# A change to a kernel

A Trainium2 kernel in raw Bass. Each change is traced through the code before it is run; then its result is given, and at the end why.

## The inputs

From the reference program:

~~~python
kernel_name = 'mk_adj_ffn_d1_adj_r2_f9a23a'
~~~

The reference program's inputs, by name, type and shape:

~~~text
x: float32 [64, 128, 128]
adj: int32 [128, 128]
L0_gnn_W: float32 [4, 128, 32]
L0_gnn_a: float32 [4, 64]
L0_ffn_Wr: float32 [128, 8]
L0_ffn_br: float32 [8]
L0_ffn_W1: float32 [8, 128, 256]
L0_ffn_b1: float32 [8, 256]
L0_ffn_W2: float32 [8, 256, 128]
L0_ffn_b2: float32 [8, 128]
L0_ffn_gamma: float32 [128]
L0_ffn_beta: float32 [128]
~~~

## The kernel

This version passes the check below. Parts that the changes do not touch are left out, as marked.

~~~python
from contextlib import ExitStack
import concourse.bass as bass
from concourse import mybir
F32 = mybir.dt.float32
BF16 = mybir.dt.bfloat16
U32 = mybir.dt.uint32
I32 = mybir.dt.int32
ALU = mybir.AluOpType
ACT = mybir.ActivationFunctionType
AX = mybir.AxisListType
P = 128
HEADS, HS = 4, 32
COLS = HS + 2
WHC = HEADS * COLS
PARTS = 3
GRP = 4
EPS = 1e-5
ALPHA = 0.2
MASK = -float(2 ** 53)
R_EI, R_HOT, R_EJ, R_MAX = 0, PARTS, PARTS + PARTS * HEADS, 2 * PARTS + PARTS * HEADS
def gat_moe_kernel(nc, x, adj, gat_w, gat_a, wr, br, w1, b1, w2, b2, gamma, beta,
                   ident_c, select_c, onehot_c, ej_dram, em_dram, id_dram, tw_dram, out):
    NB = x.shape[0]
    E, _, FF = w1.shape
    FC = FF // P
    GROUPS = NB // GRP
    HALF = NB // 2
    HCOLS = HALF * HEADS
    CAP = float(-(-NB * P * 5 // (4 * E)))
    SLOTW = FF + FC
    with ExitStack() as ctx:
        def sb(name, shape, dt=F32):
            return ctx.enter_context(nc.sbuf_tensor(name, shape, dt))
        def sem(name):
            return ctx.enter_context(nc.semaphore(name))
        X = sb("X", [P, NB * P])
        WH = sb("WH", [P, NB * WHC])
        ROWS = sb("ROWS", [P, NB * 512], BF16)
        LX = sb("LX", [P, NB * P], BF16)
        ident = sb("ident", [P, P])
        identb = sb("identb", [P, P], BF16)
        ident4 = sb("ident4", [P, 512], BF16)
        mask4 = sb("mask4", [P, 512], BF16)
        selects = sb("selects", [P, 3 * P], BF16)
        sel_ej, sel_max, sel_b2 = (selects[:, P * n:P * n + P] for n in range(3))
        wx = sb("wx", [P, WHC])
        stats = sb("stats", [P, 2, GRP * 6])
        mv = sb("mv", [P, 2, GRP * 2])
        rstd = sb("rstd", [P, 2, GRP])
        mv2 = sb("mv2", [P, NB * 2])
        rstd2 = sb("rstd2", [P, NB])
        neg_half = sb("neg_half", [P, GRP])
        slot_a = sb("slot_a", [P, 2, 512])
        slot_b = sb("slot_b", [P, 2, 512])
        mx = sb("mx", [P, NB * HEADS])
        parts = sb("parts", [P, 2 * PARTS, P], BF16)
# ... lines 57 to 66 left out
        zs = sb("zs", [P, 2, 512])
        zsum = sb("zsum", [P, NB])
        onehotf, selectf = lre[:, 0, :], lre[:, 1, 0:3 * P]
        abc, wa = dif[:, 0, 0:2 * P], dif[:, 1, 0:2 * P]
        onehot = prb[:, 0, 0:256].bitcast(BF16)
        adji, maskf = hexp[:, 0, 0:P].bitcast(I32), hexp[:, 1, 0:P]
        table_at = 0
        def table(words, rows=NB * 3 // 4):
# ... lines 75 to 93 left out
        ones = sb("ones", [P, P])
        ids = sb("ids", [1, 2 * NB], U32)
        wtok = sb("wtok", [P, 2 * NB])
        PS = ctx.enter_context(nc.psum_tensor("PS", [P, 8, 512], F32))
        ld_x = [sem("ld_x0"), sem("ld_x1")]
        ld_c, ld_adj, ld_w, ld_f = sem("ld_c"), sem("ld_adj"), sem("ld_w"), sem("ld_f")
        setup_done = sem("setup_done")
        zeroed, hot_cast, hot_laid = sem("zeroed"), sem("hot_cast"), sem("hot_laid")
        consts, chain, wx_ready, ones_set = sem("consts"), sem("chain"), sem("wx_ready"), sem("ones_set")
        b1_turned, b1_laid = sem("b1_turned"), sem("b1_laid")
        b2_parts, b2_zero, b2_laid = sem("b2_parts"), sem("b2_zero"), sem("b2_laid")
        a_stats, a_mv, a_rstd = sem("a_stats"), sem("a_mv"), sem("a_rstd")
        a_xn, a_xnT, a_xT, a_wh, a_kept = sem("a_xn"), sem("a_xnT"), sem("a_xT"), sem("a_wh"), sem("a_kept")
        s_parts, s_turned, s_kept = sem("s_parts"), sem("s_turned"), sem("s_kept")
        ej_out, ej_rows, em_out, em_rows = sem("ej_out"), sem("ej_rows"), sem("em_out"), sem("em_rows")
        t_ps, t_mx = sem("t_ps"), sem("t_mx")
        x_ps, x_mp, x_l, x_d, x_p, x_av = (sem(f"x_{n}") for n in ("ps", "mp", "l", "d", "p", "av"))
        x_rec, x_hn, x_hm, x_he, x_el, x_x1 = (sem(f"x_{n}") for n in ("rec", "hn", "hm", "he", "el", "x1"))
        x_st, x_mv, x_kmv, x_keep, x_rs, x_z, x_zt, x_ze, x_zm = (
            sem(f"x_{n}") for n in ("st", "mv", "kmv", "keep", "rs", "z", "zt", "ze", "zm"))
        r_mm, r_sub, r_exp, r_top, r_dram, r_load = (sem(f"r_{n}") for n in ("mm", "sub", "exp", "top", "dram", "load"))
        f_w, f_h, f_g, f_p, f_z, f_r1, f_r, f_st = (
            sem(f"f_{n}") for n in ("w", "h", "g", "p", "z", "r1", "r", "st"))
        f_mv, f_rs, f_y, f_xb, f_o = (sem(f"f_{n}") for n in ("mv", "rs", "y", "xb", "o"))
        stored = [sem("stored0"), sem("stored1")]
        ln_x = X[:, :]
        def wait(eng, s, n):
            if isinstance(n, int) and n <= 0:
                return
            eng.wait_ge(s, n)
        def wait_apart(eng, s, n):
            if not isinstance(n, int):
                eng.reg_alu(counts[eng], n - 1, 1, ALU.add)
                n = counts[eng]
                eng.wait_ge(setup_done, 1)
                eng.wait_ge(setup_done, 1)
            wait(eng, s, n)
        def groups(eng, step, lo, hi, peel, drain):
            for n in range(lo, lo + peel):
                step(n, n % 2)
            with eng.Fori((lo + peel) // 2, hi // 2) as i:
                for q in range(2):
                    step(i * 2 + q, q)
            for n in range(hi, hi + drain):
                step(n, n % 2)
        def due(n, lo=0, hi=GROUPS):
            return not isinstance(n, int) or lo <= n < hi
        def at(n, width, count=1):
            return bass.ds(n * width, width * count)
        def batches(tile, b, count=GRP):
            return tile[:, at(b, P, count)]
# ... lines 145 to 149 left out
        def y_of(q, k, j):
            return PS[:, 4 + 2 * q + k // 2, ((k % 2) * 2 + j) * P:((k % 2) * 2 + j + 1) * P]
        def hid(k):
            return prb[:, k, :] if k < 2 else hexp[:, k - 2, :]
# ... lines 154 to 157 left out
        block = ctx.enter_context(nc.Block())
        @block.sync
        def _(sp):
            for c in range(2):
                b = c * HALF
                sp.dma_start(ln_x[:, b * P:(b + HALF) * P].rearrange("p (b f) -> p b f", f=P),
                             x[b:b + HALF].rearrange("b p f -> p b f")).then_inc(ld_x[c], 16)
                if c == 0:
                    sp.dma_start(wx[:, :].rearrange("p (h c) -> p h c", c=COLS)[:, :, 0:HS],
                                 gat_w.rearrange("h f d -> f h d")).then_inc(ld_w, 16)
                    sp.dma_start(abc[:, :], gat_a.rearrange("h d -> (h d)").partition_broadcast(P)).then_inc(ld_w, 16)
                    sp.dma_start(ident[:, :], ident_c).then_inc(ld_c, 16)
                    sp.dma_start(selectf[:, :], select_c).then_inc(ld_c, 16)
                    sp.dma_start(onehotf[:, :], onehot_c).then_inc(ld_c, 16)
                    sp.dma_start(adji[:, :], adj).then_inc(ld_adj, 16)
            sp.wait_ge(hot_cast, 1)
            sp.wait_ge(zeroed, 2)
            hot = onehot[R_HOT:R_EJ, :].unsqueeze(1).to_broadcast([R_EJ - R_HOT, NB, 512])
            sp.dma_start(ROWS[R_HOT:R_EJ, :].rearrange("p (b c) -> p b c", c=512), hot).then_inc(hot_laid, 16)
            for c in range(2):
                rows = slice(c * HCOLS, (c + 1) * HCOLS)
                sp.wait_ge(s_kept, c + 1)
                sp.dma_start(ej_dram[:, rows, :].rearrange("p r t -> r p t"), partsT[:, 0:PARTS, :]).then_inc(ej_out, 16)
                sp.wait_ge(ej_out, 16 * (c + 1))
                sp.dma_start(ROWS[R_EJ:R_MAX, c * HALF * 512:(c + 1) * HALF * 512],
                             ej_dram[:, rows, :].rearrange("p r t -> p (r t)")).then_inc(ej_rows, 16)
                for p in range(PARTS):
                    r0 = R_HOT + HEADS * p
                    sp.dma_start(LX[r0:r0 + HEADS, c * HALF * P:(c + 1) * HALF * P].rearrange("h (b t) -> h b t", t=P),
                                 ej_dram[p, rows, :].rearrange("(b h) t -> h b t", h=HEADS)).then_inc(ej_rows, 16)
            for c in range(2):
                rows = slice(c * HCOLS, (c + 1) * HCOLS)
                cols = slice(c * HALF * 512, (c + 1) * HALF * 512)
# ... lines 191 to 193 left out
                for k, r0 in ((0, R_EI), (1, R_MAX)):
                    sp.dma_start(ROWS[r0:r0 + PARTS, cols],
                                 em_dram[PARTS * k:PARTS * k + PARTS, rows, :].rearrange("p r t -> p (r t)")
                                 ).then_inc(em_rows, 16)
            sp.wait_ge(x_mp, NB * 3 // 4)
            sp.dma_start(b2f[:, :], b2.rearrange("e d -> (e d)").partition_broadcast(1)).then_inc(ld_f, 16)
            sp.dma_start(b1rows[:, :], b1.rearrange("e (c p) -> (e c) p", p=P)).then_inc(ld_f, 16)
            sp.dma_start(wrt[:, :], wr).then_inc(ld_f, 16)
# ... lines 202 to 226 left out
        def _(pool):
            as3 = lambda v: v.rearrange("p (b f) -> p b f", f=P)
            def inverse_std(n, q, done):
                nc.gpsimd.tensor_scalar(rstd[:, q, :], mv[:, q, 1:2 * GRP:2], EPS, None, ALU.add).then_inc(done, 1)
                wait(pool, done, 2 * n + 1)
                nc.gpsimd.tensor_tensor(rstd[:, q, :], rstd[:, q, :], neg_half[:, :], ALU.pow).then_inc(done, 1)
            def normalise(n, dst, mean, inv, done):
                wide = lambda v: v.unsqueeze(2).to_broadcast([P, GRP, P])
                nc.gpsimd.tensor_tensor(as3(dst), as3(batches(X, n * GRP)), wide(mean), ALU.subtract).then_inc(done, 1)
                wait_apart(pool, done, 2 * n + 1)
                nc.gpsimd.tensor_tensor(as3(dst), as3(dst), wide(inv), ALU.mult).then_inc(done, 1)
            rows32 = ROWS[:, :].bitcast(U32)
            nc.gpsimd.memset(neg_half[:, :], -0.5).then_inc(setup_done, 1)
            pool.wait_ge(setup_done, 1)
            nc.gpsimd.memset(rows32[:, NB * 128:], 0).then_inc(zeroed, 1)
            def a_step(n, q):
                wait_apart(pool, a_mv, GRP * (n + 1))
                inverse_std(n, q, a_rstd)
                wait(pool, a_rstd, 2 * (n + 1))
                wait_apart(pool, a_xnT, n - 1)
                normalise(n, slot_a[:, q, :], mv[:, q, 0:2 * GRP:2], rstd[:, q, :], a_xn)
            groups(pool, a_step, 0, GROUPS, 2, 0)
            def x_step(n, q):
                if due(n - 2):
                    g = n - 2
                    wait_apart(pool, x_el, g + 1)
                    nc.gpsimd.tensor_tensor(batches(X, g * GRP), batches(X, g * GRP), elu[:, q, :],
                                            ALU.add).then_inc(x_x1, 1)
                    wait_apart(pool, x_mv, GRP * (g + 1))
                    inverse_std(g, q, x_rs)
                    wait(pool, x_rs, 2 * (g + 1))
                    wait_apart(pool, x_zt, g - 1)
                    normalise(g, zs[:, q, :], mv[:, q, 0:2 * GRP:2], rstd[:, q, :], x_z)
                    nc.gpsimd.tensor_copy(rstd2[:, at(g, GRP)], rstd[:, q, :]).then_inc(x_keep, 1)
# ... lines 261 to 277 left out
        def _(dve):
            linked = [0]
            def link(ins):
                linked[0] += 1
                ins.then_inc(chain, 1)
                dve.wait_ge(chain, linked[0])
            rows32 = ROWS[:, :].bitcast(U32)
            nc.vector.memset(LX[:, :].bitcast(U32), 0).then_inc(ones_set, 1)
            dve.wait_ge(ones_set, 1)
            nc.vector.memset(LX[0:PARTS, :], 1.0).then_inc(ones_set, 1)
            nc.vector.memset(rows32[:, 0:NB * 128], 0).then_inc(zeroed, 1)
            nc.vector.memset(ones[:, :], 1.0).then_inc(ones_set, 1)
            dve.wait_ge(ld_c, 48)
            nc.vector.tensor_copy(identb[:, :], ident[:, :]).then_inc(consts, 1)
            nc.vector.tensor_copy(ident4[:, :].rearrange("p (r c) -> p r c", c=P),
# ... lines 293 to 307 left out
            def group_stats(n, q, source, done, done_mv, read, used, uses):
                wait(dve, read, GRP * (n - 1))
                for k in range(GRP):
                    nc.vector.bn_stats(stats[:, q, 6 * k:6 * k + 6], source(k)).then_inc(done, 1)
                wait(dve, done, GRP * (n + 1))
                wait_apart(dve, used, uses)
                for k in range(GRP):
                    nc.vector.bn_aggr(mv[:, q, 2 * k:2 * k + 2], stats[:, q, 6 * k:6 * k + 6]).then_inc(done_mv, 1)
            def a_step(n, q):
                if isinstance(n, int) and n == 0:
                    dve.wait_ge(ld_x[0], 16)
                    dve.wait_ge(ld_x[1], 16)
                group_stats(n, q, lambda k: batches(X, n * GRP + k, 1), a_stats, a_mv, a_mv, a_xn, 2 * (n - 1))
            groups(dve, a_step, 0, GROUPS, 2, 0)
            def split(values, first):
                v3 = lambda v: v.rearrange("p (n o) -> p n o", o=1)
                link(nc.vector.tensor_copy(v3(parts[:, first, :]), values))
                link(nc.vector.tensor_tensor(v3(res1[:, :]), values, v3(parts[:, first, :]), ALU.subtract))
                link(nc.vector.tensor_copy(parts[:, first + 1, :], res1[:, :]))
                nc.vector.tensor_tensor(parts[:, first + 2, :], res1[:, :], parts[:, first + 1, :],
                                        ALU.subtract).then_inc(s_parts, 1)
            for c in range(2):
                dve.wait_ge(a_kept, GROUPS * (c + 1))
                if c:
                    dve.wait_ge(s_turned, c)
# ... lines 333 to 337 left out
                nc.vector.tensor_copy(partsT[:, 0:PARTS, :].rearrange("p a b -> p (a b)"),
                                      PS[:, 7, 0:PARTS * P // 2].bitcast(BF16)).then_inc(s_kept, 1)
                link(nc.vector.memset(ej, 1.0))
            def t_step(n, q):
                for k in range(GRP):
                    b = n * GRP + k
                    wait(dve, t_ps, b + 1)
                    nc.vector.tensor_reduce(mx[:, at(b, HEADS)], PS[:, k, :].rearrange("p (h j) -> p h j", j=P),
                                            AX.X, ALU.max).then_inc(t_mx, 1)
            groups(dve, t_step, 0, GROUPS, 2, 0)
            for c in range(2):
                dve.wait_ge(t_mx, NB)
                dve.wait_ge(s_turned, 2 + c)
                s3 = lambda v: v.rearrange("p (n o) -> p n o", o=1)
                mc = mx[:, c * HCOLS:(c + 1) * HCOLS]
# ... lines 353 to 355 left out
                link(nc.vector.scalar_tensor_tensor(lr, top, 1 / ALPHA, top, ALU.mult, ALU.max))
                link(nc.vector.scalar_tensor_tensor(rmax, mc, MASK / 2, lr, ALU.is_ge, ALU.mult))
                link(nc.vector.tensor_scalar(low, mc, MASK / 2, -MASK, ALU.is_lt, ALU.mult))
                link(nc.vector.tensor_tensor(s3(eir), s3(low), ei, ALU.add))
                split(s3(eir), 0)
                dve.wait_ge(s_parts, 2 + 2 * c + 1)
                split(s3(rmax), PARTS)
                dve.wait_ge(s_turned, 2 + c + 1)
                dve.wait_ge(ej_out if c == 0 else em_out, 32 if c == 0 else 16)
                nc.vector.tensor_copy(partsT[:, :, :].rearrange("p a b -> p (a b)"),
                                      PS[:, 7, 0:PARTS * P].bitcast(BF16)).then_inc(s_kept, 1)
            def pair(u, half, g, q):
                bank = 4 + half
                avp = PS[:, bank, 0:2 * HEADS * (HS + 1)].rearrange("p (n c) -> p n c", c=HS + 1)
                wait(dve, x_av, 2 * u + 2)
                if not isinstance(u, int) or u >= 2:
                    wait(dve, x_hn, u - 1)
                nc.vector.reciprocal(rec[:, half, :].rearrange("p (n o) -> p n o", o=1), avp[:, :, HS:HS + 1]).then_inc(x_rec, 1)
                wait(dve, x_rec, u + 1)
                if half == 0:
                    wait(dve, x_el, g - 1)
                nc.vector.tensor_tensor(
                    slot_a[:, q, half * 256:half * 256 + 256].rearrange("p (n d) -> p n d", d=HS), avp[:, :, 0:HS],
                    rec[:, half, :].unsqueeze(2).to_broadcast([P, 2 * HEADS, HS]), ALU.mult).then_inc(x_hn, 1)
            def x_step(n, q):
                for k in range(GRP):
                    b = n * GRP + k
                    if due(n):
                        wait(dve, x_l, b + 1)
                        wait(dve, x_mp, b + 1)
                        wait(dve, x_p, b - 1)
                        nc.vector.tensor_tensor(dif[:, k % 2, :], lre[:, k % 2, :], PS[:, 2 + k % 2, :],
                                                ALU.add).then_inc(x_d, 1)
                    if k == 0 and due(n - 1):
                        pair(2 * n - 2, 0, n - 1, 1 - q)
                    if k == 0 and due(n - 2):
                        g = n - 2
                        wait(dve, x_he, g + 1)
                        wait(dve, x_x1, g - 1)
                        nc.vector.scalar_tensor_tensor(elu[:, q, :], hexp[:, q, :], -1.0, slot_a[:, q, :],
                                                       ALU.add, ALU.max).then_inc(x_el, 1)
                    if k == 1 and due(n - 4):
                        g = n - 4
                        wait(dve, x_ze, g + 1)
                        zt = WH[:, at(g, GRP * WHC)].rearrange("p (b c) -> p b c", c=WHC)[:, :, 0:P]
                        nc.vector.tensor_reduce(zsum[:, at(g, GRP)], zt, AX.X, ALU.add).then_inc(x_zm, 1)
                    if k == 2 and due(n - 1):
                        pair(2 * n - 1, 1, n - 1, 1 - q)
                        wait(dve, x_hn, 2 * n)
                        wait(dve, x_he, n - 2)
                        nc.vector.tensor_scalar(slot_b[:, 1 - q, :], slot_a[:, 1 - q, :], 0.0, None,
                                                ALU.min).then_inc(x_hm, 1)
                    if k == 3 and due(n - 2):
                        g = n - 2
                        wait(dve, x_x1, g + 1)
                        group_stats(g, q, lambda j: batches(X, g * GRP + j, 1), x_st, x_mv, x_mv, x_keep, g - 1)
                        wait(dve, x_mv, GRP * (g + 1))
                        nc.vector.tensor_copy(mv2[:, at(g, 2 * GRP)], mv[:, q, :]).then_inc(x_kmv, 1)
# ... lines 414 to 498 left out
            groups(dve, f_step, 0, GROUPS, 4, 2)
        @block.scalar
        def _(act):
            nc.scalar.preload_act_table(ACT.Exp)
            def a_step(n, q):
                if due(n):
                    wait(act, a_xnT, n + 1)
                    wait(act, a_wh, n - 1)
                    nc.scalar.activation(slot_b[:, q, :], PS[:, q, :], ACT.Identity).then_inc(a_xT, 1)
                if due(n - 1):
                    g, r = n - 1, 1 - q
                    wait(act, a_wh, g + 1)
                    for j in range(2):
                        nc.scalar.activation(WH[:, at(g * 2 + j, 2 * WHC)], PS[:, 2 + 2 * r + j, 0:2 * WHC],
                                             ACT.Identity).then_inc(a_kept, 1)
            groups(act, a_step, 0, GROUPS, 2, 1)
            def x_step(n, q):
                for k in range(GRP):
                    b = n * GRP + k
                    if due(n):
                        wait(act, x_ps, b + 1)
                        wait(act, x_d, b - 1)
                        nc.scalar.activation(lre[:, k % 2, :], PS[:, k % 2, :], ACT.Relu,
                                             scale=1 / ALPHA - 1).then_inc(x_l, 1)
                    if not isinstance(b, int) or 1 <= b <= NB:
                        wait(act, x_d, b)
                        wait(act, x_av, b - 2)
                        nc.scalar.activation(prb[:, (k + 1) % 2, :], dif[:, (k + 1) % 2, :], ACT.Exp,
                                             scale=ALPHA).then_inc(x_p, 1)
                    if k == 3 and due(n - 1):
                        wait(act, x_hm, n)
                        wait(act, x_el, n - 2)
                        nc.scalar.activation(hexp[:, 1 - q, :], slot_b[:, 1 - q, :], ACT.Exp).then_inc(x_he, 1)
                    if k == 3 and due(n - 3):
                        g, r = n - 3, 1 - q
                        wait(act, x_zt, g + 1)
                        zt = WH[:, at(g, GRP * WHC)].rearrange("p (b c) -> p b c", c=WHC)[:, :, 0:P]
                        nc.scalar.activation(zt, PS[:, 6 + r, :].rearrange("p (b f) -> p b f", f=P),
                                             ACT.Identity).then_inc(x_ze, 1)
# ... lines 538 to 567 left out
        def _(pe):
            pe.wait_ge(ld_c, 48)
            pe.wait_ge(wx_ready, 2)
            def a_step(n, q):
                if due(n):
                    wait(pe, a_xn, 2 * (n + 1))
                    wait(pe, a_xT, n - 1)
                    for k in range(GRP):
                        last = nc.tensor.transpose(PS[:, q, k * P:k * P + P], slot_a[:, q, k * P:k * P + P], ident[:, :])
                    last.then_inc(a_xnT, 1)
                if due(n - 1):
                    g, r = n - 1, 1 - q
                    wait(pe, a_xT, g + 1)
                    wait(pe, a_kept, 2 * (g - 1))
                    for k in range(GRP):
                        last = nc.tensor.matmul(PS[:, 2 + 2 * r + k // 2, (k % 2) * WHC:(k % 2 + 1) * WHC],
                                                slot_b[:, r, k * P:k * P + P], wx[:, :], start=True, stop=True)
                    last.then_inc(a_wh, 1)
            groups(pe, a_step, 0, GROUPS, 2, 1)
            def turn(count):
                psb = PS[:, 7, :].bitcast(BF16)
                for p in range(count):
                    last = nc.tensor.transpose(psb[:, p * P:p * P + P], parts[:, p, :], identb[:, :])
                last.then_inc(s_turned, 1)
            pe.wait_ge(consts, 4)
            for c in range(2):
                pe.wait_ge(s_parts, c + 1)
                wait(pe, s_kept, c)
                turn(PARTS)
            pe.wait_ge(hot_laid, 16)
            pe.wait_ge(ej_rows, 16 * 8)
            def t_step(n, q):
                for k in range(GRP):
                    b = n * GRP + k
                    wait(pe, t_mx, b - 3)
                    if isinstance(b, int) and b < GRP:
                        pe.wait_ge(a_kept, 2 * GROUPS)
                    nc.tensor.matmul(PS[:, k, :], identb[:, :], mask4[:, :], start=True, stop=False)
                    nc.tensor.matmul(PS[:, k, :], sel_ej, ROWS[:, at(b, 512)], start=False, stop=True).then_inc(t_ps, 1)
            groups(pe, t_step, 0, GROUPS, 2, 0)
            for c in range(2):
                pe.wait_ge(s_parts, 2 + 2 * (c + 1))
                pe.wait_ge(s_kept, 2 + c)
                turn(2 * PARTS)
            pe.wait_ge(s_kept, 4)
            pe.wait_ge(em_rows, 16 * 4)
            pe.wait_ge(ones_set, 3)
            pe.wait_ge(t_mx, NB)
            def attend(b, k, half, bank):
                wait(pe, x_p, b + 1)
                for h in range(HEADS):
                    o = half * HEADS * (HS + 1) + h * (HS + 1)
                    v = WH[:, bass.ds(b * WHC + h * COLS, HS + 1)]
                    last = nc.tensor.matmul(PS[:, bank, o:o + HS + 1], prb[:, k % 2, h * P:h * P + P], v,
                                            start=True, stop=True)
                last.then_inc(x_av, 1)
            def x_step(n, q):
                for k in range(GRP):
                    b = n * GRP + k
                    if due(n):
                        wait(pe, x_l, b - 1)
                        nc.tensor.matmul(PS[:, k % 2, :], mask4[:, 0:P], ident4[:, :], start=True, stop=False)
                        nc.tensor.matmul(PS[:, k % 2, :], LX[:, at(b, P)], ROWS[:, at(b, 512)],
                                         start=False, stop=True).then_inc(x_ps, 1)
                        wait(pe, x_d, b - 1)
                        nc.tensor.matmul(PS[:, 2 + k % 2, :], mask4[:, 0:P], ident4[:, :], start=True, stop=False)
                        nc.tensor.matmul(PS[:, 2 + k % 2, :], LX[:, at(b, P)], ROWS[:, at(b, 512)], start=False, stop=False)
                        nc.tensor.matmul(PS[:, 2 + k % 2, :], sel_max, ROWS[:, at(b, 512)],
                                         start=False, stop=True).then_inc(x_mp, 1)
                    if not isinstance(b, int) or 2 <= b < NB + 2:
                        if k < 2:
                            if k == 0:
                                wait(pe, x_hn, 2 * n - 2)
                            attend(b - 2, k, k % 2, 5)
                        else:
                            if k == 2:
                                wait(pe, x_hn, 2 * n - 1)
                            attend(b - 2, k, k % 2, 4)
                if due(n - 3):
                    g, r = n - 3, 1 - q
                    wait(pe, x_z, 2 * (g + 1))
                    wait(pe, x_ze, g - 1)
                    for k in range(GRP):
                        last = nc.tensor.transpose(PS[:, 6 + r, k * P:k * P + P], zs[:, r, k * P:k * P + P], ident[:, :])
                    last.then_inc(x_zt, 1)
            groups(pe, x_step, 0, GROUPS, 4, 4)
            pe.wait_ge(x_d, NB)
            pe.wait_ge(ld_f, 16 * (7 + FC))
# ... lines 656 to 659 left out
            nc.tensor.matmul(PS[0:NB, 1, 0:E], ones[0:NB, 0:NB], rt[:, 2, :], start=True, stop=True).then_inc(r_mm, 1)
            pe.wait_ge(r_load, 32)
            pe.wait_ge(b2_laid, 16)
            def f_step(n, q):
                for k in range(GRP):
                    if due(n):
                        b = n * GRP + k
# ... lines 667 to 693 left out
def constants(heads, parts):
    import numpy as np
    select = np.zeros((P, 3 * P), np.float32)
    select[R_EJ:R_EJ + parts, 0:P] = 1
    select[R_MAX:R_MAX + parts, P:2 * P] = -1
    select[0:parts, 2 * P:3 * P] = 1
    onehot = np.zeros((P, heads * P), np.float32)
    for p in range(parts):
        for h in range(heads):
            onehot[R_HOT + heads * p + h, h * P:(h + 1) * P] = 1
    return {"c_ident": np.eye(P, dtype=np.float32), "c_select": select, "c_onehot": onehot}
_INS = ["x", "adj", "L0_gnn_W", "L0_gnn_a", "L0_ffn_Wr", "L0_ffn_br", "L0_ffn_W1", "L0_ffn_b1", "L0_ffn_W2",
        "L0_ffn_b2", "L0_ffn_gamma", "L0_ffn_beta"]
def kernel(**inputs):
# ... lines 708 to 713 left out
    for name in _INS:
        a = _np.ascontiguousarray(inputs[name])
        arrays[f"in_{name}"] = a
        args.append(nc.dram_tensor(f"in_{name}", a.shape, _mybir.dt.from_np(a.dtype), kind="ExternalInput").ap())
    for name, a in constants(HEADS, PARTS).items():
        arrays[name] = a
        args.append(nc.dram_tensor(name, a.shape, _mybir.dt.from_np(a.dtype), kind="ExternalInput").ap())
    nb = inputs["x"].shape[0]
    for name, shape, dt in (("ej_dram", (PARTS, nb * HEADS, P), BF16), ("em_dram", (2 * PARTS, nb * HEADS, P), BF16),
                            ("id_dram", (nb, 2), U32), ("tw_dram", (nb, 2), F32)):
        args.append(nc.dram_tensor(name, shape, dt, kind="Internal").ap())
    args.append(nc.dram_tensor("out_0", (nb, P, P), F32, kind="ExternalOutput").ap())
# ... lines 726 to 729 left out
~~~

## The check

Each version is built for the chip and then run in the instruction-level simulator with its race detector on. The run must end, and the outputs must be finite and agree with the reference within bounds. A version can fail by a data race, a semaphore race, a deadlock, NaN or inf, wrong values, a read of memory that it has not written, or a refusal by the build. The simulator fills memory that was never written with NaN and refuses most reads of bytes that still belong to an earlier tile. The race detector takes semaphore waits and drains, with what follows from them, as order. Queue order serves between TensorE's matmuls and transposes, except in the row-tile case below; on another engine it does not order a compute instruction's write after an earlier compute instruction's read, whatever the distance. It also counts as data races, when nothing orders them, two engines on one PSUM bank and 32-partition quadrant, reads included; two matmuls from different row tiles of one tiling mode into one bank and quadrant; and two Pool instructions in which different Q7 cores both read or both write the same 16 partitions, the cores being counted from each operand's start partition. A wait on an engine's compute instruction covers its earlier compute instructions. Most reads of SBUF or PSUM bytes last written under another tensor's name are refused, padding included.

## Change 1, to the kernel above

~~~diff
--- before.py
+++ after.py
@@ -17,7 +17,7 @@
 EPS = 1e-5
 ALPHA = 0.2
 MASK = -float(2 ** 53)
-R_EI, R_HOT, R_EJ, R_MAX = 0, PARTS, PARTS + PARTS * HEADS, 2 * PARTS + PARTS * HEADS
+R_EJ, R_EI, R_HOT, R_MAX = 0, PARTS, 2 * PARTS, 2 * PARTS + PARTS * HEADS
 def gat_moe_kernel(nc, x, adj, gat_w, gat_a, wr, br, w1, b1, w2, b2, gamma, beta,
                    ident_c, select_c, onehot_c, ej_dram, em_dram, id_dram, tw_dram, out):
     NB = x.shape[0]
@@ -25,9 +25,11 @@
     FC = FF // P
     GROUPS = NB // GRP
     HALF = NB // 2
+    HG = GROUPS // 2
     HCOLS = HALF * HEADS
     CAP = float(-(-NB * P * 5 // (4 * E)))
     SLOTW = FF + FC
+    X_LOADS = ((0, 2 * GRP), (2 * GRP, HALF), (HALF, NB))
     with ExitStack() as ctx:
         def sb(name, shape, dt=F32):
             return ctx.enter_context(nc.sbuf_tensor(name, shape, dt))
@@ -50,6 +52,7 @@
         mv2 = sb("mv2", [P, NB * 2])
         rstd2 = sb("rstd2", [P, NB])
         neg_half = sb("neg_half", [P, GRP])
+        zero = sb("zero", [P, 1])
         slot_a = sb("slot_a", [P, 2, 512])
         slot_b = sb("slot_b", [P, 2, 512])
         mx = sb("mx", [P, NB * HEADS])
@@ -95,17 +98,20 @@
         ids = sb("ids", [1, 2 * NB], U32)
         wtok = sb("wtok", [P, 2 * NB])
         PS = ctx.enter_context(nc.psum_tensor("PS", [P, 8, 512], F32))
-        ld_x = [sem("ld_x0"), sem("ld_x1")]
+        ld_x = [sem(f"ld_x{n}") for n in range(len(X_LOADS))]
         ld_c, ld_adj, ld_w, ld_f = sem("ld_c"), sem("ld_adj"), sem("ld_w"), sem("ld_f")
         setup_done = sem("setup_done")
         zeroed, hot_cast, hot_laid = sem("zeroed"), sem("hot_cast"), sem("hot_laid")
         consts, chain, wx_ready, ones_set = sem("consts"), sem("chain"), sem("wx_ready"), sem("ones_set")
+        lx_zeroed, zero_set = sem("lx_zeroed"), sem("zero_set")
         b1_turned, b1_laid = sem("b1_turned"), sem("b1_laid")
         b2_parts, b2_zero, b2_laid = sem("b2_parts"), sem("b2_zero"), sem("b2_laid")
         a_stats, a_mv, a_rstd = sem("a_stats"), sem("a_mv"), sem("a_rstd")
-        a_xn, a_xnT, a_xT, a_wh, a_kept = sem("a_xn"), sem("a_xnT"), sem("a_xT"), sem("a_wh"), sem("a_kept")
+        a_xn_v, a_xn_p = sem("a_xn_v"), sem("a_xn_p")
+        a_xnT, a_xT, a_wh, a_kept = sem("a_xnT"), sem("a_xT"), sem("a_wh"), sem("a_kept")
         s_parts, s_turned, s_kept = sem("s_parts"), sem("s_turned"), sem("s_kept")
-        ej_out, ej_rows, em_out, em_rows = sem("ej_out"), sem("ej_rows"), sem("em_out"), sem("em_rows")
+        ej_out, em_out = sem("ej_out"), sem("em_out")
+        ej_rows, ej_lx, em_rows = ([sem(f"{n}{c}") for c in range(2)] for n in ("ej_rows", "ej_lx", "em_rows"))
         t_ps, t_mx = sem("t_ps"), sem("t_mx")
         x_ps, x_mp, x_l, x_d, x_p, x_av = (sem(f"x_{n}") for n in ("ps", "mp", "l", "d", "p", "av"))
         x_rec, x_hn, x_hm, x_he, x_el, x_x1 = (sem(f"x_{n}") for n in ("rec", "hn", "hm", "he", "el", "x1"))
@@ -116,7 +122,8 @@
             sem(f"f_{n}") for n in ("w", "h", "g", "p", "z", "r1", "r", "st"))
         f_mv, f_rs, f_y, f_xb, f_o = (sem(f"f_{n}") for n in ("mv", "rs", "y", "xb", "o"))
         stored = [sem("stored0"), sem("stored1")]
-        ln_x = X[:, :]
+        ZSUM = 2 * HEADS * (HS + 1)
+        VB = GRP // 2
         def wait(eng, s, n):
             if isinstance(n, int) and n <= 0:
                 return
@@ -128,9 +135,11 @@
                 eng.wait_ge(setup_done, 1)
                 eng.wait_ge(setup_done, 1)
             wait(eng, s, n)
-        def groups(eng, step, lo, hi, peel, drain):
+        def groups(eng, step, lo, hi, peel, drain, between=None):
             for n in range(lo, lo + peel):
                 step(n, n % 2)
+            if between:
+                between()
             with eng.Fori((lo + peel) // 2, hi // 2) as i:
                 for q in range(2):
                     step(i * 2 + q, q)
@@ -158,33 +167,27 @@
         block = ctx.enter_context(nc.Block())
         @block.sync
         def _(sp):
-            for c in range(2):
-                b = c * HALF
-                sp.dma_start(ln_x[:, b * P:(b + HALF) * P].rearrange("p (b f) -> p b f", f=P),
-                             x[b:b + HALF].rearrange("b p f -> p b f")).then_inc(ld_x[c], 16)
-                if c == 0:
-                    sp.dma_start(wx[:, :].rearrange("p (h c) -> p h c", c=COLS)[:, :, 0:HS],
-                                 gat_w.rearrange("h f d -> f h d")).then_inc(ld_w, 16)
-                    sp.dma_start(abc[:, :], gat_a.rearrange("h d -> (h d)").partition_broadcast(P)).then_inc(ld_w, 16)
-                    sp.dma_start(ident[:, :], ident_c).then_inc(ld_c, 16)
-                    sp.dma_start(selectf[:, :], select_c).then_inc(ld_c, 16)
-                    sp.dma_start(onehotf[:, :], onehot_c).then_inc(ld_c, 16)
-                    sp.dma_start(adji[:, :], adj).then_inc(ld_adj, 16)
+            for c, (b, e) in enumerate(X_LOADS):
+                sp.dma_start(X[:, b * P:e * P].rearrange("p (b f) -> p b f", f=P),
+                             x[b:e].rearrange("b p f -> p b f")).then_inc(ld_x[c], 16)
             sp.wait_ge(hot_cast, 1)
             sp.wait_ge(zeroed, 2)
-            hot = onehot[R_HOT:R_EJ, :].unsqueeze(1).to_broadcast([R_EJ - R_HOT, NB, 512])
-            sp.dma_start(ROWS[R_HOT:R_EJ, :].rearrange("p (b c) -> p b c", c=512), hot).then_inc(hot_laid, 16)
+            hot = onehot[R_HOT:R_MAX, :].unsqueeze(1).to_broadcast([R_MAX - R_HOT, NB, 512])
+            sp.dma_start(ROWS[R_HOT:R_MAX, :].rearrange("p (b c) -> p b c", c=512), hot).then_inc(hot_laid, 16)
+            sp.wait_ge(lx_zeroed, 1)
+            one = onehot[R_EI:R_HOT, 0:P].unsqueeze(1).to_broadcast([PARTS, NB, P])
+            sp.dma_start(LX[R_EI:R_HOT, :].rearrange("p (b c) -> p b c", c=P), one).then_inc(hot_laid, 16)
             for c in range(2):
                 rows = slice(c * HCOLS, (c + 1) * HCOLS)
                 sp.wait_ge(s_kept, c + 1)
                 sp.dma_start(ej_dram[:, rows, :].rearrange("p r t -> r p t"), partsT[:, 0:PARTS, :]).then_inc(ej_out, 16)
                 sp.wait_ge(ej_out, 16 * (c + 1))
-                sp.dma_start(ROWS[R_EJ:R_MAX, c * HALF * 512:(c + 1) * HALF * 512],
-                             ej_dram[:, rows, :].rearrange("p r t -> p (r t)")).then_inc(ej_rows, 16)
+                sp.dma_start(ROWS[R_EJ:R_EI, c * HALF * 512:(c + 1) * HALF * 512],
+                             ej_dram[:, rows, :].rearrange("p r t -> p (r t)")).then_inc(ej_rows[c], 16)
                 for p in range(PARTS):
                     r0 = R_HOT + HEADS * p
                     sp.dma_start(LX[r0:r0 + HEADS, c * HALF * P:(c + 1) * HALF * P].rearrange("h (b t) -> h b t", t=P),
-                                 ej_dram[p, rows, :].rearrange("(b h) t -> h b t", h=HEADS)).then_inc(ej_rows, 16)
+                                 ej_dram[p, rows, :].rearrange("(b h) t -> h b t", h=HEADS)).then_inc(ej_lx[c], 16)
             for c in range(2):
                 rows = slice(c * HCOLS, (c + 1) * HCOLS)
                 cols = slice(c * HALF * 512, (c + 1) * HALF * 512)
@@ -194,7 +197,7 @@
                 for k, r0 in ((0, R_EI), (1, R_MAX)):
                     sp.dma_start(ROWS[r0:r0 + PARTS, cols],
                                  em_dram[PARTS * k:PARTS * k + PARTS, rows, :].rearrange("p r t -> p (r t)")
-                                 ).then_inc(em_rows, 16)
+                                 ).then_inc(em_rows[c], 16)
             sp.wait_ge(x_mp, NB * 3 // 4)
             sp.dma_start(b2f[:, :], b2.rearrange("e d -> (e d)").partition_broadcast(1)).then_inc(ld_f, 16)
             sp.dma_start(b1rows[:, :], b1.rearrange("e (c p) -> (e c) p", p=P)).then_inc(ld_f, 16)
@@ -230,21 +233,24 @@
                 nc.gpsimd.tensor_scalar(rstd[:, q, :], mv[:, q, 1:2 * GRP:2], EPS, None, ALU.add).then_inc(done, 1)
                 wait(pool, done, 2 * n + 1)
                 nc.gpsimd.tensor_tensor(rstd[:, q, :], rstd[:, q, :], neg_half[:, :], ALU.pow).then_inc(done, 1)
-            def normalise(n, dst, mean, inv, done):
-                wide = lambda v: v.unsqueeze(2).to_broadcast([P, GRP, P])
-                nc.gpsimd.tensor_tensor(as3(dst), as3(batches(X, n * GRP)), wide(mean), ALU.subtract).then_inc(done, 1)
+            def normalise(n, dst, mean, inv, done, first=0):
+                wide = lambda v: v.unsqueeze(2).to_broadcast([P, GRP - first, P])
+                nc.gpsimd.tensor_tensor(as3(dst), as3(batches(X, n * GRP + first, GRP - first)), wide(mean),
+                                        ALU.subtract).then_inc(done, 1)
                 wait_apart(pool, done, 2 * n + 1)
                 nc.gpsimd.tensor_tensor(as3(dst), as3(dst), wide(inv), ALU.mult).then_inc(done, 1)
             rows32 = ROWS[:, :].bitcast(U32)
             nc.gpsimd.memset(neg_half[:, :], -0.5).then_inc(setup_done, 1)
+            nc.gpsimd.memset(zero[:, :], 0.0).then_inc(zero_set, 1)
             pool.wait_ge(setup_done, 1)
             nc.gpsimd.memset(rows32[:, NB * 128:], 0).then_inc(zeroed, 1)
             def a_step(n, q):
+                wait(pool, a_xn_v, VB * (n - 1))
                 wait_apart(pool, a_mv, GRP * (n + 1))
                 inverse_std(n, q, a_rstd)
                 wait(pool, a_rstd, 2 * (n + 1))
                 wait_apart(pool, a_xnT, n - 1)
-                normalise(n, slot_a[:, q, :], mv[:, q, 0:2 * GRP:2], rstd[:, q, :], a_xn)
+                normalise(n, slot_a[:, q, VB * P:], mv[:, q, 2 * VB:2 * GRP:2], rstd[:, q, VB:], a_xn_p, VB)
             groups(pool, a_step, 0, GROUPS, 2, 0)
             def x_step(n, q):
                 if due(n - 2):
@@ -281,11 +287,7 @@
                 linked[0] += 1
                 ins.then_inc(chain, 1)
                 dve.wait_ge(chain, linked[0])
-            rows32 = ROWS[:, :].bitcast(U32)
-            nc.vector.memset(LX[:, :].bitcast(U32), 0).then_inc(ones_set, 1)
-            dve.wait_ge(ones_set, 1)
-            nc.vector.memset(LX[0:PARTS, :], 1.0).then_inc(ones_set, 1)
-            nc.vector.memset(rows32[:, 0:NB * 128], 0).then_inc(zeroed, 1)
+            nc.vector.memset(LX[:, :].bitcast(U32), 0).then_inc(lx_zeroed, 1)
             nc.vector.memset(ones[:, :], 1.0).then_inc(ones_set, 1)
             dve.wait_ge(ld_c, 48)
             nc.vector.tensor_copy(identb[:, :], ident[:, :]).then_inc(consts, 1)
@@ -314,11 +316,18 @@
                 for k in range(GRP):
                     nc.vector.bn_aggr(mv[:, q, 2 * k:2 * k + 2], stats[:, q, 6 * k:6 * k + 6]).then_inc(done_mv, 1)
             def a_step(n, q):
-                if isinstance(n, int) and n == 0:
-                    dve.wait_ge(ld_x[0], 16)
-                    dve.wait_ge(ld_x[1], 16)
-                group_stats(n, q, lambda k: batches(X, n * GRP + k, 1), a_stats, a_mv, a_mv, a_xn, 2 * (n - 1))
-            groups(dve, a_step, 0, GROUPS, 2, 0)
+                for c, (b, _) in enumerate(X_LOADS):
+                    if isinstance(n, int) and n * GRP == b:
+                        dve.wait_ge(ld_x[c], 16)
+                if due(n):
+                    group_stats(n, q, lambda k: batches(X, n * GRP + k, 1), a_stats, a_mv, a_mv, a_xn_p, 2 * (n - 1))
+                if due(n - 1):
+                    wait(dve, a_xnT, n - 2)
+                    wait_apart(dve, a_rstd, 2 * n)
+                    for k in range(VB):
+                        nc.vector.tensor_scalar(slot_a[:, 1 - q, k * P:k * P + P], batches(X, (n - 1) * GRP + k, 1),
+                                                mv[:, 1 - q, 2 * k:2 * k + 1], rstd[:, 1 - q, k:k + 1], ALU.subtract,
+                                                ALU.mult).then_inc(a_xn_v, 1)
             def split(values, first):
                 v3 = lambda v: v.rearrange("p (n o) -> p n o", o=1)
                 link(nc.vector.tensor_copy(v3(parts[:, first, :]), values))
@@ -326,7 +335,7 @@
                 link(nc.vector.tensor_copy(parts[:, first + 1, :], res1[:, :]))
                 nc.vector.tensor_tensor(parts[:, first + 2, :], res1[:, :], parts[:, first + 1, :],
                                         ALU.subtract).then_inc(s_parts, 1)
-            for c in range(2):
+            def ej_parts(c):
                 dve.wait_ge(a_kept, GROUPS * (c + 1))
                 if c:
                     dve.wait_ge(s_turned, c)
@@ -338,15 +347,17 @@
                 nc.vector.tensor_copy(partsT[:, 0:PARTS, :].rearrange("p a b -> p (a b)"),
                                       PS[:, 7, 0:PARTS * P // 2].bitcast(BF16)).then_inc(s_kept, 1)
                 link(nc.vector.memset(ej, 1.0))
+            groups(dve, a_step, 0, HG, 4, 0)
+            groups(dve, a_step, HG, GROUPS, 4, 1, between=lambda: ej_parts(0))
+            ej_parts(1)
             def t_step(n, q):
                 for k in range(GRP):
                     b = n * GRP + k
                     wait(dve, t_ps, b + 1)
                     nc.vector.tensor_reduce(mx[:, at(b, HEADS)], PS[:, k, :].rearrange("p (h j) -> p h j", j=P),
                                             AX.X, ALU.max).then_inc(t_mx, 1)
-            groups(dve, t_step, 0, GROUPS, 2, 0)
-            for c in range(2):
-                dve.wait_ge(t_mx, NB)
+            def em_parts(c):
+                dve.wait_ge(t_mx, HALF * (c + 1))
                 dve.wait_ge(s_turned, 2 + c)
                 s3 = lambda v: v.rearrange("p (n o) -> p n o", o=1)
                 mc = mx[:, c * HCOLS:(c + 1) * HCOLS]
@@ -356,18 +367,29 @@
                 link(nc.vector.scalar_tensor_tensor(lr, top, 1 / ALPHA, top, ALU.mult, ALU.max))
                 link(nc.vector.scalar_tensor_tensor(rmax, mc, MASK / 2, lr, ALU.is_ge, ALU.mult))
                 link(nc.vector.tensor_scalar(low, mc, MASK / 2, -MASK, ALU.is_lt, ALU.mult))
+                link(nc.vector.scalar_tensor_tensor(rmax, low, 1 / ALPHA - 1, rmax, ALU.mult, ALU.add))
                 link(nc.vector.tensor_tensor(s3(eir), s3(low), ei, ALU.add))
                 split(s3(eir), 0)
                 dve.wait_ge(s_parts, 2 + 2 * c + 1)
                 split(s3(rmax), PARTS)
+            def em_keep(c):
                 dve.wait_ge(s_turned, 2 + c + 1)
                 dve.wait_ge(ej_out if c == 0 else em_out, 32 if c == 0 else 16)
                 nc.vector.tensor_copy(partsT[:, :, :].rearrange("p a b -> p (a b)"),
                                       PS[:, 7, 0:PARTS * P].bitcast(BF16)).then_inc(s_kept, 1)
+            groups(dve, t_step, 0, HG, 2, 0)
+            em_parts(0)
+            groups(dve, t_step, HG, GROUPS, 2, 0, between=lambda: em_keep(0))
+            em_parts(1)
+            em_keep(1)
+            def keep_sums(g):
+                nc.vector.tensor_copy(zsum[:, at(g, GRP)], PS[:, 4, ZSUM:ZSUM + GRP]).then_inc(x_zm, 1)
             def pair(u, half, g, q):
                 bank = 4 + half
                 avp = PS[:, bank, 0:2 * HEADS * (HS + 1)].rearrange("p (n c) -> p n c", c=HS + 1)
                 wait(dve, x_av, 2 * u + 2)
+                if half == 0 and due(g - 3):
+                    keep_sums(g - 3)
                 if not isinstance(u, int) or u >= 2:
                     wait(dve, x_hn, u - 1)
                 nc.vector.reciprocal(rec[:, half, :].rearrange("p (n o) -> p n o", o=1), avp[:, :, HS:HS + 1]).then_inc(x_rec, 1)
@@ -386,19 +408,18 @@
                         wait(dve, x_p, b - 1)
                         nc.vector.tensor_tensor(dif[:, k % 2, :], lre[:, k % 2, :], PS[:, 2 + k % 2, :],
                                                 ALU.add).then_inc(x_d, 1)
+                    if k == 0 and due(n - 4):
+                        wait(dve, x_zt, n - 3)
                     if k == 0 and due(n - 1):
                         pair(2 * n - 2, 0, n - 1, 1 - q)
+                    elif k == 0 and due(n - 4):
+                        keep_sums(n - 4)
                     if k == 0 and due(n - 2):
                         g = n - 2
                         wait(dve, x_he, g + 1)
                         wait(dve, x_x1, g - 1)
                         nc.vector.scalar_tensor_tensor(elu[:, q, :], hexp[:, q, :], -1.0, slot_a[:, q, :],
                                                        ALU.add, ALU.max).then_inc(x_el, 1)
-                    if k == 1 and due(n - 4):
-                        g = n - 4
-                        wait(dve, x_ze, g + 1)
-                        zt = WH[:, at(g, GRP * WHC)].rearrange("p (b c) -> p b c", c=WHC)[:, :, 0:P]
-                        nc.vector.tensor_reduce(zsum[:, at(g, GRP)], zt, AX.X, ALU.add).then_inc(x_zm, 1)
                     if k == 2 and due(n - 1):
                         pair(2 * n - 1, 1, n - 1, 1 - q)
                         wait(dve, x_hn, 2 * n)
@@ -499,7 +520,17 @@
             groups(dve, f_step, 0, GROUPS, 4, 2)
         @block.scalar
         def _(act):
+            act.dma_start(adji[:, :], adj).then_inc(ld_adj, 16)
+            act.dma_start(ident[:, :], ident_c).then_inc(ld_c, 16)
+            act.dma_start(wx[:, :].rearrange("p (h c) -> p h c", c=COLS)[:, :, 0:HS],
+                          gat_w.rearrange("h f d -> f h d")).then_inc(ld_w, 16)
+            act.dma_start(abc[:, :], gat_a.rearrange("h d -> (h d)").partition_broadcast(P)).then_inc(ld_w, 16)
+            act.dma_start(selectf[:, :], select_c).then_inc(ld_c, 16)
+            act.dma_start(onehotf[:, :], onehot_c).then_inc(ld_c, 16)
             nc.scalar.preload_act_table(ACT.Exp)
+            act.wait_ge(zero_set, 1)
+            nc.scalar.activation(ROWS[:, 0:NB * 256].bitcast(F32), zero[:, :].to_broadcast([P, NB * 128]),
+                                 ACT.Identity).then_inc(zeroed, 1)
             def a_step(n, q):
                 if due(n):
                     wait(act, a_xnT, n + 1)
@@ -570,7 +601,8 @@
             pe.wait_ge(wx_ready, 2)
             def a_step(n, q):
                 if due(n):
-                    wait(pe, a_xn, 2 * (n + 1))
+                    wait(pe, a_xn_v, VB * (n + 1))
+                    wait(pe, a_xn_p, 2 * (n + 1))
                     wait(pe, a_xT, n - 1)
                     for k in range(GRP):
                         last = nc.tensor.transpose(PS[:, q, k * P:k * P + P], slot_a[:, q, k * P:k * P + P], ident[:, :])
@@ -583,35 +615,36 @@
                         last = nc.tensor.matmul(PS[:, 2 + 2 * r + k // 2, (k % 2) * WHC:(k % 2 + 1) * WHC],
                                                 slot_b[:, r, k * P:k * P + P], wx[:, :], start=True, stop=True)
                     last.then_inc(a_wh, 1)
-            groups(pe, a_step, 0, GROUPS, 2, 1)
-            def turn(count):
+            def turn(count, parts_due, kept_due):
+                pe.wait_ge(s_parts, parts_due)
+                wait(pe, s_kept, kept_due)
                 psb = PS[:, 7, :].bitcast(BF16)
                 for p in range(count):
                     last = nc.tensor.transpose(psb[:, p * P:p * P + P], parts[:, p, :], identb[:, :])
                 last.then_inc(s_turned, 1)
+            groups(pe, a_step, 0, HG, 2, 0)
             pe.wait_ge(consts, 4)
-            for c in range(2):
-                pe.wait_ge(s_parts, c + 1)
-                wait(pe, s_kept, c)
-                turn(PARTS)
-            pe.wait_ge(hot_laid, 16)
-            pe.wait_ge(ej_rows, 16 * 8)
+            groups(pe, a_step, HG, GROUPS, 2, 1, between=lambda: turn(PARTS, 1, 0))
+            turn(PARTS, 2, 1)
             def t_step(n, q):
+                if isinstance(n, int) and n == 0:
+                    pe.wait_ge(a_kept, 2 * GROUPS)
+                if isinstance(n, int) and n % HG == 0:
+                    pe.wait_ge(ej_rows[n // HG], 16)
                 for k in range(GRP):
                     b = n * GRP + k
                     wait(pe, t_mx, b - 3)
-                    if isinstance(b, int) and b < GRP:
-                        pe.wait_ge(a_kept, 2 * GROUPS)
                     nc.tensor.matmul(PS[:, k, :], identb[:, :], mask4[:, :], start=True, stop=False)
-                    nc.tensor.matmul(PS[:, k, :], sel_ej, ROWS[:, at(b, 512)], start=False, stop=True).then_inc(t_ps, 1)
-            groups(pe, t_step, 0, GROUPS, 2, 0)
-            for c in range(2):
-                pe.wait_ge(s_parts, 2 + 2 * (c + 1))
-                pe.wait_ge(s_kept, 2 + c)
-                turn(2 * PARTS)
+                    nc.tensor.matmul(PS[:, k, :], sel_ej[0:PARTS, :], ROWS[0:PARTS, at(b, 512)],
+                                     start=False, stop=True).then_inc(t_ps, 1)
+            groups(pe, t_step, 0, HG, 2, 0)
+            groups(pe, t_step, HG, GROUPS, 2, 0, between=lambda: turn(2 * PARTS, 4, 2))
+            turn(2 * PARTS, 6, 3)
             pe.wait_ge(s_kept, 4)
-            pe.wait_ge(em_rows, 16 * 4)
-            pe.wait_ge(ones_set, 3)
+            pe.wait_ge(ej_lx[0], 16 * PARTS)
+            pe.wait_ge(em_rows[0], 16 * 2)
+            pe.wait_ge(hot_laid, 32)
+            pe.wait_ge(ones_set, 1)
             pe.wait_ge(t_mx, NB)
             def attend(b, k, half, bank):
                 wait(pe, x_p, b + 1)
@@ -621,35 +654,40 @@
                     last = nc.tensor.matmul(PS[:, bank, o:o + HS + 1], prb[:, k % 2, h * P:h * P + P], v,
                                             start=True, stop=True)
                 last.then_inc(x_av, 1)
+            def turn_z(g, r):
+                wait(pe, x_z, 2 * (g + 1))
+                wait(pe, x_ze, g - 1)
+                wait(pe, x_zm, g)
+                for k in range(GRP):
+                    nc.tensor.matmul(PS[:, 4, ZSUM + k:ZSUM + k + 1], zs[:, r, k * P:k * P + P], ones[:, 0:1],
+                                     start=True, stop=True)
+                for k in range(GRP):
+                    last = nc.tensor.transpose(PS[:, 6 + r, k * P:k * P + P], zs[:, r, k * P:k * P + P], ident[:, :])
+                last.then_inc(x_zt, 1)
             def x_step(n, q):
+                if isinstance(n, int) and n == 3:
+                    pe.wait_ge(ej_lx[1], 16 * PARTS)
+                    pe.wait_ge(em_rows[1], 16 * 2)
                 for k in range(GRP):
                     b = n * GRP + k
                     if due(n):
                         wait(pe, x_l, b - 1)
-                        nc.tensor.matmul(PS[:, k % 2, :], mask4[:, 0:P], ident4[:, :], start=True, stop=False)
                         nc.tensor.matmul(PS[:, k % 2, :], LX[:, at(b, P)], ROWS[:, at(b, 512)],
-                                         start=False, stop=True).then_inc(x_ps, 1)
+                                         start=True, stop=True).then_inc(x_ps, 1)
                         wait(pe, x_d, b - 1)
                         nc.tensor.matmul(PS[:, 2 + k % 2, :], mask4[:, 0:P], ident4[:, :], start=True, stop=False)
                         nc.tensor.matmul(PS[:, 2 + k % 2, :], LX[:, at(b, P)], ROWS[:, at(b, 512)], start=False, stop=False)
                         nc.tensor.matmul(PS[:, 2 + k % 2, :], sel_max, ROWS[:, at(b, 512)],
                                          start=False, stop=True).then_inc(x_mp, 1)
                     if not isinstance(b, int) or 2 <= b < NB + 2:
-                        if k < 2:
-                            if k == 0:
-                                wait(pe, x_hn, 2 * n - 2)
-                            attend(b - 2, k, k % 2, 5)
-                        else:
-                            if k == 2:
-                                wait(pe, x_hn, 2 * n - 1)
-                            attend(b - 2, k, k % 2, 4)
-                if due(n - 3):
-                    g, r = n - 3, 1 - q
-                    wait(pe, x_z, 2 * (g + 1))
-                    wait(pe, x_ze, g - 1)
-                    for k in range(GRP):
-                        last = nc.tensor.transpose(PS[:, 6 + r, k * P:k * P + P], zs[:, r, k * P:k * P + P], ident[:, :])
-                    last.then_inc(x_zt, 1)
+                        if k == 0:
+                            wait(pe, x_hn, 2 * n - 2)
+                    if k == 2:
+                        wait(pe, x_hn, 2 * n - 1 if due(n, hi=GROUPS + 1) else 2 * GROUPS)
+                    if k == 2 and due(n - 3):
+                        turn_z(n - 3, 1 - q)
+                    if not isinstance(b, int) or 2 <= b < NB + 2:
+                        attend(b - 2, k, k % 2, 5 if k < 2 else 4)
             groups(pe, x_step, 0, GROUPS, 4, 4)
             pe.wait_ge(x_d, NB)
             pe.wait_ge(ld_f, 16 * (7 + FC))
@@ -660,6 +698,7 @@
             nc.tensor.matmul(PS[0:NB, 1, 0:E], ones[0:NB, 0:NB], rt[:, 2, :], start=True, stop=True).then_inc(r_mm, 1)
             pe.wait_ge(r_load, 32)
             pe.wait_ge(b2_laid, 16)
+            pe.wait_ge(x_ze, GROUPS)
             def f_step(n, q):
                 for k in range(GRP):
                     if due(n):
@@ -698,6 +737,7 @@
     select[R_MAX:R_MAX + parts, P:2 * P] = -1
     select[0:parts, 2 * P:3 * P] = 1
     onehot = np.zeros((P, heads * P), np.float32)
+    onehot[R_EI:R_EI + parts] = 1
     for p in range(parts):
         for h in range(heads):
             onehot[R_HOT + heads * p + h, h * P:(h + 1) * P] = 1
~~~

### Trace

1. The diff in order. Row constants: EJ 0-2, EI 3-5, HOT 6-17, MAX 18-20. New `HG`, `X_LOADS`, `zero`; semaphores split. `groups` gains `between`. SP loads X in three pieces, fills HOT rows of `ROWS` and EI rows of `LX` by DMA, and counts `ej_rows`, `ej_lx`, `em_rows` per half. Pool normalises the upper half of each group in the a phase. DVE normalises the lower half and interleaves `ej_parts`, `em_parts`, `em_keep`. `rmax` gains a term. Sums over z move to PE (bank 4, columns from 264). ACT issues the constant loads and zeroes half of `ROWS`. PE turns inside its loops, uses a 3-row `sel_ej`, and drops the mask from `x_ps`. `onehot` rows 3-5 become 1.

2. Sizes. `partsT` rows map to HCOLS = HALF*4 over 128 partitions, which points to NB = 64, GROUPS = 16, HG = 8, HCOLS = 128. Loads are batches 0-7, 8-31, 32-63, starting groups 0, 2, 8. DVE peels 0-3 and 8-11 as ints, so all three `ld_x` waits are emitted. SBUF grows by one column.

3. Row layout. Are EJ rows kept out of the score product? `LX` rows 0-2 stay zero, rows 3-5 are one, rows 6-17 hold ej at `R_HOT + HEADS*p`, matching the one-hot rows. `sel_ej[0:PARTS]` is one there, and `sel_max` picks 18-20. The K=3 operands start at partition 0. The K=128 and K=3 matmuls into one bank are different tiling modes and share row group 0, so they are not two row tiles of one mode.

4. Zeroing. ACT writes `ROWS[:, 0:NB*256].bitcast(F32)` (8192 words) and Pool `rows32[:, NB*128:]` the other 8192. `zero` is set by Pool, and ACT waits `zero_set`. SP waits `zeroed` 2, `hot_cast` and `lx_zeroed` before its fills; PE waits `hot_laid` 32, the full count of two DMAs. `ones` has one increment and PE waits 1. Any unseen wait on `ones_set` lies in left-out lines. Every byte has a writer before its read.

5. Same-engine overwrite of `mv[:, q]`. DVE reads it for group n-2 in step n-1 and `bn_aggr` rewrites it in step n. Queue order is not enough. `wait(dve, done, GRP * (n + 1))` waits for step n's own `bn_stats`, issued after those reads, so they are covered. Pool's reads are covered by `a_xn_p` 2(n-1).

6. `rstd[:, q]`: Pool rewrites it at n after `wait(pool, a_xn_v, VB * (n - 1))`, all DVE reads through n-2; its own reads are covered through `a_mv`, which follows `a_xn_p`. DVE's reads for group n-1 follow `a_rstd` 2n, which also follows the `bn_aggr`. `slot_a`: DVE waits `a_xnT` n-2, so group n-3's transposes are done. The pointer scalars are both fp32 [P,1]. Pool's widths agree: 256 columns, two means, two inverses.

7. Can the interleaved a phase lock? DVE runs steps 0-11, then `ej_parts(0)` needs `a_kept` 16, groups 0-7. PE runs steps 8 and 9, then `turn(PARTS, 1, 0)` waits for `s_parts` 1. DVE step 11 needs `a_xnT` 9 (PE step 8), `a_xn_p` 20 (Pool group 9, needing `a_xnT` 8) and `a_rstd` 22 (Pool step 10, needing `a_xn_v` 18 and `a_mv` 44, from DVE steps 9 and 10). PE step 9 needs `a_xn_v` 20, from DVE step 10. ACT step 8 keeps group 7 from PE step 8. Every need is earlier. Step 16 normalises group 15, and `turn(PARTS, 2, 1)` follows.

8. Is `ej_parts(0)` safe beside a_step? ACT writes `WH` columns of later groups, the turn uses bank 7, a_step banks 0-5. The definitions of `res1` and the middle of `ej_parts` are left out, so their storage stays open.

9. The t phase. DVE does groups 0-7, `em_parts(0)` at `t_mx` 32, groups 8-9, then `em_keep(0)` needing `s_turned` 3. PE's groups 8-9 need at most `t_mx` 36, met by DVE step 8; then it turns on `s_parts` 4 and `s_kept` 2. `em_parts(1)` waits `s_turned` 3 before rewriting `parts`; `em_keep(1)` waits `em_out` 16. The em DMAs write rows 3-5 and 18-20 while PE reads only rows 0-2: no overlap.

10. Values without the mask in `x_ps`. A masked entry in a normal row has a moderate `lre`, and the other bank still holds -2^53, so exp gives 0. In a fully masked row `low` = 2^53, `lre` = 4*2^53, and the new `rmax` is 4*2^53, exact in bf16; the other bank gives -2^53 + 2^53 - 4*2^53. The sum is 0, uniform as before. `low` is linked before it is used.

11. Sums in bank 4. `zs.T @ ones` gives per feature the sum over tokens, what reducing the transpose gave. Columns 264-267 lie beyond the 264 used by `avp`. Start matmuls clear the bank's bits, but every attend has `start=True, stop=True`, so no open sum is lost.

12. Bank 4 collisions. At PE step n, k=2, the wait is `x_hn` 2n-1, the half-0 pair of DVE step n; that pair includes `keep_sums(n-4)`. `turn_z(n-3)` also waits `x_zm` n-3. DVE waits `x_zt` n-3 before reading. Middle trip n=8: PE writes sum 5 after `x_zm` 5; DVE reads sum 4 after `x_zt` 5. Drain n=17: PE waits `x_hn` 32 and `x_zm` 14, given by DVE's `elif` at 17. At 18 PE writes sum 15 after `x_zm` 15; DVE at 19 reads after `x_zt` 16. Sixteen `x_zm` increments in all, if DVE's loop drains four steps (that call is left out).

13. Does the earlier `turn_z` lock? At step n it needs `x_z` for n-3: Pool step n-1, DVE step n-1 at k=3, batch 4n-1. That needs `x_p` 4n-2, hence `x_av` 4n-4, issued in PE step n-1. ACT's `x_ze` lags further. No cycle.

14. The half-1 waits `ej_lx[1]` 48 and `em_rows[1]` 32 come at int n=3, before batch 32, and before the `x_mp` 48 that lets tables overwrite `ROWS`. DVE's removed `x_ze` wait is replaced by `x_ze` GROUPS on PE before f_step. Other readers of `WH` or banks 6 and 7 in f_step and the router are left out.

15. Weighing: no printed line leads to a fault. The riskiest access is PE writing sums into bank 4 beside DVE's reads, closed by `wait(pe, x_hn, 2 * n - 1 ...)` together with `wait(pe, x_zm, g)`. The remaining risk is unseen aliasing of work buffers and the f phase's dependence on the removed wait. The forecast is a pass.

Verdict before the run: it passes the check (chance of passing: 80 in 100).

### Result

The version passed the check.

## Why change 1 passed

A near version failed with a data race:

~~~text
RaceCondition: Single-core race (core 0)
READ(X) without proper synchronization with prior op WRITE(X) that updates ld_x1 to 16, but this READ only waited on ld_x1 >= 0.
Prior Instruction I-53 :  SP DMACopy out=[dt.float32@X_set+2048:[[8192, 128], [128, 16], [1, 128]]] in=[dt.float32@in_x_set+262144:[[512, 32], [16384, 16], [1, 512]]] queue=qSPDynamicHW mode=Copy oob_is_err=True cce_op=AluOpType.bypass single_packet=False dst_dge_shape=(262144, 4, 512, 16, 1048576, 32, 0, 1) ant_dge_precooked=False  update:S[ld_x1]+=16
Current Instruction I-611 : DVE BNStats out=[dt.float32@stats_set:[[48, 128], [1, 6]]] in=[dt.float32@X_set:R[DVE_tmp_618][[8192, 128], [1, 128]]]  update:S[a_stats]++1
~~~

From that version to this one (the hunks that bear on the fault; 8 others are left out):

~~~diff
--- before.py
+++ after.py
@@ -30,5 +30,5 @@
     CAP = float(-(-NB * P * 5 // (4 * E)))
     SLOTW = FF + FC
-    X_LOADS = ((0, NB // 4), (NB // 4, HALF), (HALF, NB))
+    X_LOADS = ((0, 2 * GRP), (2 * GRP, HALF), (HALF, NB))
     with ExitStack() as ctx:
         def sb(name, shape, dt=F32):
@@ -347,5 +348,5 @@
                                       PS[:, 7, 0:PARTS * P // 2].bitcast(BF16)).then_inc(s_kept, 1)
                 link(nc.vector.memset(ej, 1.0))
-            groups(dve, a_step, 0, HG, 2, 0)
+            groups(dve, a_step, 0, HG, 4, 0)
             groups(dve, a_step, HG, GROUPS, 4, 1, between=lambda: ej_parts(0))
             ej_parts(1)
~~~

The easiest place to break was DVE's wait on the X loads. In `a_step` it is emitted only `if isinstance(n, int) and n * GRP == b`, so each piece must begin at a group that `groups` peels as a Python int. The code gives this rule; inside `Fori` the index is not an int and no wait is emitted.

The row length 8192 in the message gives NB = 64. The near version cut X at `NB // 4` = batch 16, group 4, with peel 2: its int steps below HG were 0 and 1. The wait on `ld_x1` was therefore never emitted. The message shows this: I-53 writes 16 batches from X_set+2048 (16 * 128), and I-611, a BNStats whose X offset sits in a register, had "only waited on ld_x1 >= 0".

Here the pieces begin at batches 0, 8 and 32, groups 0, 2 and 8. `groups(dve, a_step, 0, HG, 4, 0)` peels 0-3 and the second call peels 8-11, so all three waits exist. Both edits are needed: group 4 under peel 4, or group 2 under peel 2, would still start in the loop (not run). Pool reads X after `a_mv`, hence after DVE.

On a chip. No chip run of this version is shown, and a pass in the simulator leaves that open.

The trace in hindsight. The forecast was right. Step 2 decided it: "DVE peels 0-3 and 8-11 as ints, so all three `ld_x` waits are emitted", exactly what the near version lacked. Step 15 ranks bank 4 as riskiest instead; the near run failed first on X.

Step 7's `a_xn_v` 18 and `a_mv` 44, step 12's `x_hn` 32 and `x_zm` 14, and step 13's `x_av` 4n-4 all hold.

Step 2 inferred NB = 64; the message's row of 8192 = 64 * 128 confirms it. Steps 8, 12 and 14 left doubts on unprinted lines: storage in `ej_parts`, DVE's drain count, and readers in f_step. The pass settles these for the checker.

To carry over. When a load is split into pieces whose waits are emitted only at the integer step at which the piece begins, check that each piece's first group falls among the peeled steps of the loop that reads it, not inside the register-indexed loop.
